# A change to a kernel

A Trainium2 kernel in raw Bass. Each change is traced through the code before it is run; then its result is given, and at the end why.

## The inputs

The reference program's inputs, by name, type and shape:

~~~text
L0_attn_x: float32 [32, 256, 128]
L0_attn_Wq: float32 [128, 128]
L0_attn_bq: float32 [128]
L0_attn_Wk: float32 [128, 128]
L0_attn_bk: float32 [128]
L0_attn_Wv: float32 [128, 128]
L0_attn_bv: float32 [128]
L0_attn_Wo: float32 [128, 128]
L0_attn_bo: float32 [128]
L0_attn_prior_lambda: float32 []
L0_ffn_gate_w: float32 [12, 128]
L0_ffn_expert_bias: float32 [12]
L0_ffn_w1: float32 [8, 256, 128]
L0_ffn_w2: float32 [8, 128, 256]
~~~

## The kernel

This version passes the check below. Parts that the changes do not touch are left out, as marked.

~~~python
from contextlib import ExitStack
import concourse.bass as bass
from concourse import mybir
F32 = mybir.dt.float32
F32R = mybir.dt.float32r
BF16 = mybir.dt.bfloat16
I32 = mybir.dt.int32
ALU = mybir.AluOpType
ACT = mybir.ActivationFunctionType
AX = mybir.AxisListType
P = 128
def wait(eng, sem, value):
    if not (isinstance(value, int) and value <= 0):
        eng.wait_ge(sem, value)
# ... lines 15 to 21 left out
def build(nc, x, wq, bq, wk, bk, wv, bv, wo, bo, lam, gate, ebias, w1, w2, ident, tri, prior, out, reach):
    N, D = x.shape
    E = gate.shape[1]
    FE = w1.shape[1] // 256
    L = prior.shape[0]
# ... lines 27 to 35 left out
    DENSE = (1, 7)
# ... lines 37 to 40 left out
    TS = max(n for _, n in SEG)
    GS = 256
    groups = [FE * n * P // GS if q in DENSE else (2 * n * P + FE * (GS - 1)) // GS for q, (_, n) in enumerate(SEG)]
# ... lines 44 to 64 left out
    ROUTED = [q for q in range(NSEG) if q not in DENSE]
# ... lines 66 to 68 left out
    chunks = [(n + 3) // 4 for n in tiles]
# ... lines 70 to 74 left out
    _, DE = counted(DENSE, [n // 2 for n in tiles])
    LB, _ = counted(DENSE, chunks)
    K0 = through(chunks)
    KB, KE = counted(ROUTED, chunks)
    H0 = through((n + 7) // 8 for n in tiles)
    OFF = [tiles[0] if q == 1 else 0 for q in range(NSEG)]
    def chunk(q, k):
        return 4 * k, min(4 * k + 4, tiles[q])
# ... lines 83 to 88 left out
    def added(b, step, q, t0, t1, each=1):
        for i, t in enumerate(range(t0, t1)):
# ... lines 91 to 96 left out
    for j in range(9):
        added(17 + j, 0, 3, 2 * j, 2 * j + 2)
    added(25, 2, 3, 18, 20)
    added(26, 0, 3, 20, 24)
    added(30, 0, 4, 12, 14)
    added(31, 0, 4, 14, 22)
    added(32, 0, 4, 22, 24)
    def plan(nxt):
        if not nxt:
            return {}
        nk = chunks[nxt]
# ... lines 108 to 118 stand in the diff
            for i, g in enumerate(groups_at):
                plans.setdefault(g, []).append((what, i))
        return plans
    BESIDE = 9
    def landed(q):
        return sum(32 * tiles[i] for i in ROUTED[NTH[q] % 2:NTH[q] + 1:2])
    assert D == P and FE * 256 == w1.shape[1] and KT == 2 and G * J == H and E == 12 and FE == 8
    ROOM = {q: (CAP[q], NTH[q] % 2) for q in ROUTED}
    xg_all = {(n, i): nc.dram_tensor(f"xg{n}_{i}", (n * GS, 2 * D), BF16).ap() for n, i in sorted(set(ROOM.values()))}
    yg_all = {(n, i): nc.dram_tensor(f"yg{n}_{i}", (n * GS + 16, D), F32).ap() for n, i in sorted(set(ROOM.values()))}
    kq_kept = nc.dram_tensor("kq_kept", (P, 4, L), BF16).ap()
    PARTS = {room: {ROOM[3]: 2, ROOM[4]: 5}.get(room, 1) for room in ROOM.values()}
    xg = {q: xg_all[ROOM[q]] for q in ROUTED}
    yg = {q: yg_all[ROOM[q]] for q in ROUTED}
    with ExitStack() as ctx:
        def sb(name, shape, dt=F32):
            return ctx.enter_context(nc.sbuf_tensor(name, shape, dt))
        def sem(name):
            return ctx.enter_context(nc.semaphore(name))
        x_all = sb("x_all", [P, TILES * D])
        big = sb("big", [P, 2 * YB * D])
        w1_f = big[:, 0:FE * 256].rearrange("p (e f) -> p e f", f=256)
        y_back = big[:].rearrange("p (t c d) -> p t c d", c=2, d=D)
# ... lines 142 to 147 stand in the diff
        tri_f = sb("tri_f", [P, P])
        tri_h = sb("tri_h", [P, P], BF16)
        ones_h = sb("ones_h", [P, P], BF16)
        zeros = sb("zeros", [P, 2 * D], BF16)
        rank = sb("rank", [P, E])
        first_slot = sb("first_slot", [P, NG])
        neg_half = sb("neg_half", [P, TS])
        stats = sb("stats", [P, TS, 6])
        meanvar = sb("meanvar", [P, TS, 2])
        var_eps = sb("var_eps", [P, TS])
        rstd = sb("rstd", [P, TS])
        xn = sb("xn", [P, XB, D])
        xs = sb("xs", [P, 2, TS, 2 * D], BF16)
        xt_f = sb("xt_f", [P, 2, 4 * P])
        logits = sb("logits", [P, TS, E])
        masked = sb("masked", [P, TS, E])
        eq = sb("eq", [P, TS, E])
        ranked = sb("ranked", [P, TS, E])
# ... lines 166 to 169 left out
        hot0 = sb("hot0", [P, TS, E])
        hot1 = sb("hot1", [P, TS, E])
        chosen = sb("chosen", [P, TS * E], BF16)
# ... lines 173 to 175 left out
        ND = max(tiles[q] for q in DENSE)
        mix = sb("mix", [P, ND, E])
# ... lines 178 to 191 left out
        base = sb("base", [P, E])
        slot_e = logits
# ... lines 194 to 238 left out
        bias_parts = sb("bias_parts", [P, 3, D], BF16)
        three_rows = sb("three_rows", [P, P], BF16)
        banks = ctx.enter_context(nc.psum_tensor("banks", [P, 8, 512], F32))
        x_in = [sem(f"x_in{s}") for s in range(HALF)]
        consts_in, w1_in, w2_in, gate_in, attn_in = (
            sem("consts_in"), sem("w1_in"), sem("w2_in"), sem("gate_in"), sem("attn_in"))
        zero_in = {k: sem(f"zero_in{k[0]}_{k[1]}") for k in xg_all}
        out_stored = sem("out_stored")
        pool_set, dve_set, pool_split, ffn_ready, tri_ready, attn_ready, attn_pool_ready = (
            sem("pool_set"), sem("dve_set"), sem("pool_split"), sem("ffn_ready"), sem("tri_ready"), sem("attn_ready"),
# ... lines 249 to 258 stand in the diff
            "up_done h_ready down_done y_ready").split()}
        scattered = [sem(f"scattered{i}") for i in range(2)]
        cols_in = [sem(f"cols_in{i}") for i in range(RX // 2)]
        y_out = [sem(f"y_out{i}") for i in range(RY // 2)]
        gathered = [sem(f"gathered{t}") for t in range(YB)]
        kq_in = [sem(f"kq_in{i}") for i in range(2)]
        kq_out = sem("kq_out")
        combined, dense_added = sem("combined"), sem("dense_added")
        A = {n: sem(f"a_{n}") for n in (
            "stats_done var_ready rstd_ready rstd_step norm_step xn_ready xn_turned xt_hi_ready xt_ready "
            "kq_done kq_hi_ready kq_ready v_done v_ready "
# ... lines 270 to 275 left out
        def tile_cols(t, n=1):
            return x_all[:, bass.ds(t * D, n * D)]
        block = ctx.enter_context(nc.Block())
        @block.sync
        def _(sp):
# ... lines 281 to 285 left out
            def clear(n, i, part=0):
                rows = xg_all[n, i].rearrange("(n p) c -> p n c", p=P)
                k = 2 * n // PARTS[n, i]
                sp.dma_start(rows[:, part * k:part * k + k, :], bc(zeros[:], 1, k)).then_inc(zero_in[n, i], 16)
# ... lines 290 to 293 left out
            sp.dma_start(ident_f[:], ident).then_inc(consts_in, 16)
            sp.dma_start(tri_f[:], tri).then_inc(consts_in, 16)
            sp.dma_start(gate_t[:], gate).then_inc(gate_in, 16)
            sp.dma_start(ebias_b[:], ebias.broadcast_to([P, E])).then_inc(gate_in, 16)
# ... lines 298 to 324 left out
            def store_y(q, g):
# ... lines 326 to 331 left out
                rows = yg[q][g * GS:(g + both) * GS, :]
                sp.dma_start(rows.rearrange("(a p j) d -> p a (j d)", a=both, p=P),
                             y_rows[:, m % RY:m % RY + both].rearrange("p a j d -> p a (j d)")
                             ).then_inc(y_out[m // 2 % (RY // 2)], 16)
            def store_out(q):
                t0, nt = SEG[q]
                if q in DENSE:
# ... lines 339 to 356 left out
            def keep_rows(b):
# ... lines 358 to 360 left out
                for part, rows in enumerate((kq_hi, kq_lo)):
                    sp.dma_start(kq_kept[:, 2 * part:2 * part + 2, :], rows[:]).then_inc(kq_out, 16)
# ... lines 363 to 399 left out
        U, Y, GR, GD, TF = (0, 1), (2, 3), 4, 5, 7
        ST, MX, PV, M = (0, 1), (2, 3, 4), 5, (6, 7)
        def MB(b):
            return PV if b < 2 else M[0]
        RB, RK = 6, 0
        @block.tensor
        def _(pe):
            def turn_tokens(q, k):
                m = K0[q] + k
                wait(pe, R["xn_ready"], m + 1)
                wait(pe, R["xtf_ready"], m)
                t0, t1 = chunk(q, k)
# ... lines 412 to 429 stand in the diff
                if q == 0:
                    pe.wait_ge(tri_ready, 1)
                pe.matmul(banks[:, RB, RK:RK + nt * E], tri_h[:], chosen[:, 0:nt * E], start=True, stop=False,
                          skip_group_check=True)
                for k in range(1, nt + 1):
                    mm = pe.matmul(banks[:, RB, RK + k * E:RK + (nt + 1) * E], ones_h[:],
                                   chosen[:, 0:(nt + 1 - k) * E], start=False, stop=k == nt, skip_group_check=True)
                mm.then_inc(R["ranked_done"], 1)
            def route(q):
# ... lines 439 to 448 stand in the diff
                count_ranks(q)
                if q == 0:
                    pe.wait_ge(ffn_ready, 1)
                    dense_up(1, 0)
                    dense_up(1, 1)
            def load_owners(q, g):
                n = min(8, groups[q] - g)
                return nc.values_load_multi_w_load_instructions(
                    owner[0:1, q % 4, g:g + n], engines=[pe.engine], min_val=0, max_val=(FE - 1) * WE,
                    skip_runtime_bounds_check_because="owner is min(FE - 1) times WE")[1]
            def up(q, g, e):
# ... lines 460 to 463 left out
                hi, lo = (x_cols[:, m // 2 % (RX // 2), part, bass.ts(m % 2, GS)] for part in range(2))
                first_layer(n, hi, lo, e)
            def first_layer(n, hi, lo, e):
                for c in range(2):
                    o = banks[:, U[n % 2], bass.ts(c, GS)]
                    w_hi = w_all[:, bass.ds(e + c * P, P)]
                    w_lo = w_all[:, bass.ds(e + 256 + c * P, P)]
                    pe.matmul(o, w_hi, hi, start=True, stop=False)
                    pe.matmul(o, w_hi, lo, start=False, stop=False)
                    mm = pe.matmul(o, w_lo, hi, start=False, stop=True)
                mm.then_inc(C["up_done"], 1)
            def dense_up(q, g):
# ... lines 476 to 478 left out
                wait(pe, C["h_ready"], n - 1)
                first_layer(n, xd_hi[:, bass.ts(g // FE, GS)], xd_lo[:, bass.ts(g // FE, GS)], g % FE * WE)
            def dense_down(q, g):
                down(q, g, g % FE * WE)
            def dense_experts(q, begun=0, nxt=None):
                for g in range(groups[q] + 2):
                    if begun <= g < groups[q]:
                        dense_up(q, g)
                    if q == 1 and g == 2:
                        pe.wait_ge(w2_in, 16)
                    if g >= 2:
# ... lines 490 to 497 stand in the diff
                m = g + (EB[q] if q not in DENSE else EE[6] if q == 7 else 0)
                if g % 2 == 0:
                    wait(pe, C["y_ready"], n - 2 if g else n - 1)
                for c in range(2):
                    w = w_all[:, bass.ds(e + 512 + 2 * c * P, 2 * P)].bitcast(F32)
                    for j in range(2):
                        o = banks[:, Y[m // 2 % 2], bass.ts(2 * (m % 2) + j, P)]
                        mm = pe.matmul(o, h_f[:, n % 4, bass.ds(c * GS + j * P, P)], w, start=c == 0 and j == 0,
                                       stop=c == 1, skip_group_check=True)
                mm.then_inc(C["down_done"], 1)
# ... lines 508 to 510 left out
            def experts(q, nxt=None, b=None, held=None):
                ng = groups[q]
                at = plan(nxt)
                begun = 0 if held is None else 2
                held = held or first_owners(q)
                for g in range(ng + 2):
                    if begun <= g < ng:
                        up(q, g, held[g])
                    if g == 1 and b is not None:
                        banks_left(b)
                    if g % 8 == 7 and g + 1 < ng:
                        held.update(zip(range(g + 1, g + 9), load_owners(q, g + 1)))
                    if 2 <= g < ng + 2:
                        down(q, g - 2, held.pop(g - 2))
                    for what, i in at.get(g, ()):
# ... lines 526 to 531 stand in the diff
                    if q == 0 and g == 1:
                        turn_tokens_of(0)
                    if q == 0 and g == 6:
                        count_ranks(2)
                    if q == 0 and g == 11:
                        pe.wait_ge(attn_pool_ready, 1)
                        pe.wait_ge(bias_ready, 1)
                        project(0)
                    if q == 0 and g == 12:
                        pe.wait_ge(R["xtf_ready"], K0[3])
                        values(0)
# ... lines 543 to 547 left out
                pe.wait_ge(A["max_done"], 16 * b + 10 if b < NBATCH else 16 * b)
                wait(pe, A["ot_ready"], b - 1)
                wait(pe, A["shift_ready"], 2 * b + 1 if b < NBATCH else 2 * b)
                wait(pe, A["x_added"], b - 1)
            def banks_back(q, nxt=None):
                pe.wait_ge(C["h_ready"], GE[q])
                pe.wait_ge(C["y_ready"], GE[q])
                if nxt:
                    pe.wait_ge(R["xtf_ready"], K0[nxt + 1])
                    pe.wait_ge(R["ranks_read"], NTH[nxt] + 1)
            pe.wait_ge(zeros_ready, 1)
# ... lines 559 to 565 stand in the diff
                wait(pe, A["x_added"], b - 3)
                for t in range(KT):
                    mm = pe.transpose(banks[:, MB(b), bass.ts(t, P)], a_xn[:, t, :], ident_f[:])
                mm.then_inc(A["xn_turned"], 1)
            def project(b):
                wait(pe, A["xt_ready"], b + 1)
                for which, w_hi, w_lo in ((0, wq_hi, wq_lo), (1, wk_hi, wk_lo)):
                    o = banks[:, MB(b), bass.ts(which, L)]
                    pe.matmul(o, w_hi[:], a_xt_hi[:], start=True, stop=False)
                    pe.matmul(o, w_hi[:], a_xt_lo[:], start=False, stop=False)
                    pe.matmul(o.rearrange("p (t c) -> p t c", t=KT), bias_parts[:, which, :], bc(three_rows[:], 1, KT),
                              start=False, stop=False)
                    mm = pe.matmul(o, w_lo[:], a_xt_hi[:], start=False, stop=True)
                mm.then_inc(A["kq_done"], 1)
            def values(b):
                wait(pe, A["xt_ready"], b + 1)
                wait(pe, A["shift_ready"], 2 * b - 1)
                for t in range(KT):
                    o = banks[:, M[1], bass.ts(t, P)]
                    pe.matmul(o, a_xt_hi[:, bass.ts(t, P)], wv_hi[:], start=True, stop=False)
                    pe.matmul(o, a_xt_hi[:, bass.ts(t, P)], wv_lo[:], start=False, stop=False)
                    mm = pe.matmul(o, a_xt_lo[:, bass.ts(t, P)], wv_hi[:], start=False, stop=True)
                mm.then_inc(A["v_done"], 1)
            def raw_half(rb, par, v, k):
                gp, qt, j = raw_tile(v)
                r, g = 32 * j, 2 * gp + k
                return pe.matmul(banks[:, MX[(16 * rb + v) % 3], bass.ts(k, L)],
                                 q_in[r:r + 32, par, g, bass.ts(qt, P)], k_op[r:r + 32, par, g, :],
                                 start=k == 0, stop=True, skip_group_check=True)
            def score_half(b, par, u, k):
                gp, kt, j = u // 8, u % 8 // 4, u % 4
                r, g = 32 * j, 2 * gp + k
                return pe.matmul(banks[:, ST[u % 2], bass.ts(k, L)], k_op[r:r + 32, par, g, bass.ts(kt, P)],
# ... lines 599 to 614 left out
            def add_band(bank, tile, r):
# ... lines 616 to 618 left out
                return pe.matmul(banks[32 * r:32 * r + 32, bank, :].rearrange("p (k c) -> p k c", k=2)[:, :, c0:c1],
                                 thirds[:], bc(band_parts[:, first:first + c1 - c0], 1, 2),
                                 start=False, stop=True, skip_group_check=True)
            def prior_to_scores(b, u0):
                for u in (u0, u0 + 1):
                    for r in range(4):
                        mm = add_band(ST[u % 2], u % 8 // 4, r)
                    mm.then_inc(A["st_done"], 1)
            def prior_to_raws(rb, v0):
                for v in (v0, v0 + 1):
                    for r in range(4):
                        mm = add_band(MX[(16 * rb + v) % 3], raw_tile(v)[1], r)
                    mm.then_inc(A["raw_done"], 1)
            def weighted(b, par, w):
# ... lines 633 to 639 left out
                for j in range(J):
                    v = v_op[:, par, kt, J * k + j].rearrange("p s c -> p (s c)")[:, bass.ds(16 * gp, 32)]
                    mm = pe.matmul(banks[32 * j:32 * j + 32, PV, bass.ts(k, L)], v,
                                   probs[:, w // 2 % 2, j, bass.ts(k, L)],
                                   start=w == 0, stop=gp == 1 and kt == 1, skip_group_check=True)
                mm.then_inc(A["pv_done"], 1)
            def turn_cols(b, par, gp):
                wait(pe, A["cols_ready"], 2 * b + gp + 1)
                o = banks[:, M[1], :].bitcast(BF16)
                for k in range(2):
                    for qt in range(KT):
                        mm = pe.transpose(o[:, bass.ts(2 * k + qt, P)],
                                          max_cols[:, gp, k, qt].rearrange("p j c -> p (j c)"), ident_h[:])
                mm.then_inc(A["cols_turned"], 1)
            def turn(b, par, ahead=True, main=True, behind=True, then=None, held=None):
                nxt = 1 - par
                for s in range(8):
# ... lines 657 to 686 left out
                    if s == 4:
                        if main:
                            weighted(b, par, 2)
                        if behind:
# ... lines 691 to 693 left out
                            for qt in range(KT):
                                for k in range(2):
                                    mm = pe.transpose(banks[:, M[1], bass.ts(2 * qt + k, P)],
                                                      ot_sb[:, k, bass.ts(qt, P)], ident_f[:])
                            mm.then_inc(A["ot_turned"], 1)
                    if s == 5:
                        if main:
                            weighted(b, par, 3)
                        if behind:
                            wait(pe, A["o_ready"], b)
                            for t in range(KT):
                                mm = pe.transpose(banks[:, M[1], bass.ts(t, P)], o_n[:, t, :], ident_f[:])
                            mm.then_inc(A["on_turned"], 1)
                    if s == 6:
                        if main:
                            weighted(b, par, 4)
                        if behind:
# ... lines 711 to 713 left out
                            for t in range(KT):
                                o = banks[:, M[0], bass.ts(t, P)]
                                pe.matmul(o, three_rows[:], bias_parts[:, 2, :], start=True, stop=False)
                                mm = pe.matmul(o, o_t[:, bass.ts(t, P)], wstage[:, 3, :], start=False, stop=True)
                            mm.then_inc(A["proj_done"], 1)
# ... lines 719 to 734 left out
            turn(-1, 1, main=False, behind=False)
            turn(0, 0, behind=False)
            held = None
            for b in range(1, NBATCH):
                if b in PHASES:
                    q, nxt = PHASES[b]
                    experts(q, nxt, b, held)
                    banks_back(q, nxt)
                then = PHASES.get(b + 1, (None,))[0]
                held = first_owners(then) if then else None
                turn(b, b % 2, ahead=b < NBATCH - 1, then=then, held=held)
            turn(NBATCH, 0, ahead=False, main=False)
            experts(6, 7)
            dense_experts(7)
        @block.scalar
        def _(act):
# ... lines 751 to 757 stand in the diff
                t0, t1 = chunk(q, k)
                turned = banks[:, TF, 0:(t1 - t0) * P]
                if q not in DENSE:
                    act.activation(xt_f[:, m % 2, 0:(t1 - t0) * P], turned, ACT.Copy).then_inc(R["xtf_ready"], 1)
                    return
                if q == 7:
# ... lines 764 to 769 stand in the diff
                nt = SEG[q][1]
                act.activation(tanh_gap[:, 0:nt], gap[:, 0:nt], ACT.Tanh, scale=0.5).then_inc(R["tanh_ready"], 1)
# ... lines 772 to 779 stand in the diff
                xt = tile_cols(SEG[q][0] + t)
                act.activation(xt, xt, ACT.Identity, bias=z_bias[:, q % 2, t:t + 1],
                               scale=z_scale[:, q % 2, t:t + 1]).then_inc(R["zero_added"], 1)
            def by_parity(ap, slots=False):
                return ap.rearrange("p (c s j) -> p c j s" if slots else "p (c j s) -> p c j s", c=2, j=2)
            def silu(q, g):
                n = GB[q] + g
                wait(act, C["up_done"], n + 1)
                wait(act, C["down_done"], n - 3)
                u, f = banks[:, U[n % 2], :], h_f[:, n % 4, :]
                if q not in DENSE:
                    u, f = by_parity(u, True), by_parity(f)
                act.activation(f, u, ACT.Silu).then_inc(C["h_ready"], 1)
            def dense_experts(q, zero=(), nxt=None):
                for g in range(groups[q] + 2):
                    if g < groups[q]:
                        silu(q, g)
                    if g == 0 and q == 1:
                        weigh(1)
                    if g == 2 and q == 1:
                        for t in range(tiles[1]):
                            add_zero_expert(1, t)
                    if g >= 3:
                        for i in zero[2 * g - 6:2 * g - 4]:
# ... lines 804 to 809 stand in the diff
                if g % 2 == 0 and g + 1 < groups[q]:
                    return
                both = g % 2 + 1
                wait(act, C["down_done"], n + 1)
                wait(act, y_out[m // 2 % (RY // 2)], 16 * (m // RY))
                first = m - g % 2
                act.activation(y_rows[:, first % RY:first % RY + both].rearrange("p a j d -> p (a j d)"),
                               banks[:, Y[m // 2 % 2], 0:both * GS], ACT.Copy).then_inc(C["y_ready"], both)
            def experts(q, nxt=None, zero=()):
                ng = groups[q]
                at = plan(nxt)
                for g in range(ng + 2):
                    if g < ng:
                        silu(q, g)
                    if 13 <= g:
                        for i in zero[g - 13:g - 12]:
                            add_zero_expert(*i)
                    if 2 <= g < ng + 2:
                        take_y(q, g - 2)
# ... lines 829 to 834 stand in the diff
                        token_cols_of(0)
                    if q == 0 and g == 5:
                        weigh(2)
                    if q == 0 and g == 11:
                        act.wait_ge(attn_ready, 1)
                        high_part(0)
                    if q == 0 and g == 14:
                        token_cols_of(1)
                    if q == 0 and g == 16:
                        high_part(1)
            wv4 = w_all[:].rearrange("p (e c) -> p e c", c=WE)
            def high_weights():
                act.wait_ge(w1_in, 16)
                act.activation(wv4[:, :, 0:256], w1_f, ACT.Copy).then_inc(high_ready, 1)
            high_weights()
            route(0)
            def token_cols_of(b):
                wait(act, A["xn_turned"], b + 1)
                wait(act, A["v_done"], b)
                act.activation(a_xt_hi[:], banks[:, MB(b), 0:L], ACT.Copy).then_inc(A["xt_hi_ready"], 1)
            def high_part(b):
                wait(act, A["kq_done"], b + 1)
                wait(act, kq_out, 32 * b)
                act.activation(kq_hi[:].rearrange("p w c -> p (w c)"), banks[:, MB(b), :],
                               ACT.Copy).then_inc(A["kq_hi_ready"], 1)
            def turn(b, par, ahead=True, main=True, behind=True, zero=None):
                for s in range(8):
                    if s == 2 and behind:
                        wait(act, A["pv_done"], 8 * b)
                        wait(act, A["ot_turned"], b - 1)
                        act.activation(ot_sb[:].rearrange("p k c -> p (k c)"),
                                       banks[:, PV, :], ACT.Copy).then_inc(A["ot_ready"], 1)
                    for u in (2 * s, 2 * s + 1):
                        if main:
# ... lines 869 to 871 left out
                            act.activation(probs[:, four % 2, u % 4, :], banks[:, ST[u % 2], :],
                                           ACT.Exp).then_inc(A["exp_done"], 1)
                    if zero:
                        q, t0, t1 = zero
                        for t in range(t0 + s * (t1 - t0) // 8, t0 + (s + 1) * (t1 - t0) // 8):
# ... lines 877 to 881 left out
                    if s == 5 and behind:
                        wait(act, A["on_turned"], b)
                        wait(act, A["proj_done"], b - 1)
                        act.activation(o_t[:], banks[:, M[1], 0:L], ACT.Copy).then_inc(A["o_ready2"], 1)
            dense_experts(1, [(0, t) for t in range(tiles[0])], 2)
            experts(0)
            turn(-1, 1, main=False, behind=False, zero=ZERO[-1])
            turn(0, 0, behind=False)
            for b in range(1, NBATCH):
                if b in PHASES:
                    experts(*PHASES[b])
                turn(b, b % 2, ahead=b < NBATCH - 1, zero=ZERO.get(b))
            turn(NBATCH, 0, ahead=False, main=False)
            experts(6, 7, [(7, t) for t in range(tiles[7])])
            dense_experts(7)
# ... lines 897 to 902 stand in the diff
            pool.memset(base[:], FAR)
            pool.memset(ones_h[:], 1.0)
            pool.iota(first_slot[:], pattern=[[GS, NG]], base=0, channel_multiplier=0,
                      allow_small_or_imprecise_dtypes=True)
            pool.iota(rank[:], pattern=[[-1, E]], base=E, channel_multiplier=0,
                      allow_small_or_imprecise_dtypes=True).then_inc(pool_set, 1)
            pool.memset(neg_half[:], -0.5)
            pool.memset(q_in[:], 0.0).then_inc(pool_set, 1)
            pool.memset(max_cols[:], 0.0)
# ... lines 912 to 917 stand in the diff
                pool.tensor_scalar(var_eps[:, half], meanvar[:, half, 1], EPS, 1.0, ALU.add,
                                   ALU.mult).then_inc(R["eps_added"], 1)
                pool.wait_ge(R["eps_added"], H0[q] + h + 1)
                pool.tensor_tensor(rstd[:, half], var_eps[:, half], neg_half[:, half],
                                   ALU.pow).then_inc(R["rstd_done"], 1)
            def token_root_all(q):
                nh = (SEG[q][1] + 7) // 8
                pool.wait_ge(R["aggr_done"], H0[q] + nh)
                whole = slice(OFF[q], OFF[q] + SEG[q][1])
                pool.tensor_scalar(var_eps[:, whole], meanvar[:, whole, 1], EPS, 1.0, ALU.add,
                                   ALU.mult).then_inc(R["eps_added"], nh)
                pool.wait_ge(R["eps_added"], H0[q] + nh)
                pool.tensor_tensor(rstd[:, whole], var_eps[:, whole], neg_half[:, whole],
                                   ALU.pow).then_inc(R["rstd_done"], nh)
# ... lines 932 to 937 left out
            def scatter_rows(q, t0, t1, paced=None):
                if t0 == 0:
                    pool.wait_ge(R["split_done"], KE[q])
# ... lines 941 to 944 left out
                for t in range(t0, t1):
                    for c in range(2):
                        pace(paced, c)
                        pool.indirect_dma_start(
                            xg[q], bass.IndirectOffsetOnAxis(slots[:, q % 4, c, t:t + 1], 0),
                            xs[:, NTH[q] % 2, t, :], None, bounds_check=CAP[q] * GS - 1,
                            oob_is_err=False).then_inc(scattered[NTH[q] % 2], 16)
            def gather_rows(q, t0, t1, paced=None):
# ... lines 953 to 955 left out
                wait(pool, combined, TB[q] + t1 - YB)
                for t in range(t0, t1):
                    for c in range(2):
                        pace(paced, c)
                        i = (TB[q] + t) % YB
                        pool.indirect_dma_start(
                            y_back[:, i, c, :], None, yg[q],
                            bass.IndirectOffsetOnAxis(slots[:, q % 4, c, t:t + 1], 0)).then_inc(gathered[i], 16)
# ... lines 964 to 977 left out
            def root(S, b, n, ve, rs, mv):
# ... lines 979 to 982 left out
                wait(pool, S["xn_ready"], b)
                pool.tensor_tensor(rs[:], ve[:], neg_half[:, 0:n], ALU.pow).then_inc(S["rstd_ready"], 1)
            def norm_apply(S, b, tile0, n, mv, rs, dst):
                wait(pool, S["var_ready"], b + 1)
                wait(pool, S["xn_turned"], b)
# ... lines 988 to 991 left out
                pool.tensor_tensor(dst[:], dst[:], bc(rs[:], 2, D), ALU.mult).then_inc(S["xn_ready"], 1)
# ... lines 993 to 997 left out
            def spread(rows, q, t0, t1, b, steps, first=0):
                n = 2 * (t1 - t0)
                normed = b + (first > 5)
                for t in range(t0, t1):
                    at = [first + (2 * (t - t0) + c) * steps // n for c in range(2)]
                    if normed * 8 + 6 <= b * 8 + at[0] and normed + 3 < NBATCH:
                        batch_norm(normed + 3)
                        normed += 1
                    same = at[0] == at[1]
                    counts = [16 * b + 2 * at[0] + (1 if same else 2), 16 * b + 2 * at[1] + 2]
                    rows(q, t, t + 1, (A["st_done"], *counts))
                if normed * 8 + 6 <= b * 8 + first + steps and normed + 3 < NBATCH:
                    batch_norm(normed + 3)
            def beside_block(rows, q, t0, t1, block, done="y_ready", root=None, over=None):
                n = 2 * (t1 - t0)
                g0, ng = over or (1, groups[block])
                halves = list(range((SEG[root][1] + 7) // 8)) if root else []
                for i, t in enumerate(range(t0, t1)):
# ... lines 1016 to 1018 left out
                    rows(q, t, t + 1, (C[done], GB[block] + after[0], GB[block] + after[1]))
# ... lines 1020 to 1033 left out
            for b, t0, t1 in ((0, 9, 12), (1, 12, 16), (2, 16, 20)):
                spread(gather_rows, 0, 4 + 2 * b, 6 + 2 * b, b, 4)
                spread(scatter_rows, 2, t0, t1, b, 4, 4)
# ... lines 1037 to 1041 left out
            for b in range(4, 15):
                t1 = t0 + (3 if b in (6, 10) else 2)
                spread(gather_rows, 2, 2 * b - 8, 2 * b - 6, b, 4)
                spread(scatter_rows, 3, t0, t1, b, 4, 4)
                t0 = t1
# ... lines 1047 to 1050 left out
            for b in range(16, 24):
                t1 = t0 + 4 - b % 2
                spread(gather_rows, 3, 2 * b - 32, 2 * b - 30, b, 4)
                spread(scatter_rows, 4, t0, t1, b, 4, 4)
                t0 = t1
# ... lines 1056 to 1075 left out
        def _(dve):
            def norm_stats(S, b, tile0, n, st, mv):
                q = next(i for i in range(HALF) if SEG[i][0] <= tile0 < SEG[i][0] + tiles[i])
                if q in DENSE:
# ... lines 1080 to 1082 left out
                wait(dve, S["stats_done"], b)
                for t in range(n):
                    i = dve.bn_stats(st[:, t, :], tile_cols(tile0 + t))
                i.then_inc(S["stats_done"], 1)
            def norm_moments(S, b, n, st, mv):
                wait(dve, S["stats_done"], b + 1)
                wait(dve, S["xn_ready"], b)
# ... lines 1090 to 1098 left out
            def token_stats(q, k):
# ... lines 1100 to 1104 left out
                for t in range(*chunk(q, k)):
                    i = dve.bn_stats(stats[:, OFF[q] + t, :], tile_cols(t0 + t))
                i.then_inc(R["stats_done"], 1)
            def token_moments(q, h):
                dve.wait_ge(R["stats_done"], min(K0[q] + 2 * h + 2, K0[q + 1]))
                wait(dve, R["xn_ready"], 0 if q == 1 else K0[q])
                for t in range(OFF[q] + 8 * h, OFF[q] + min(8 * h + 8, SEG[q][1])):
                    i = dve.bn_aggr(meanvar[:, t, :], stats[:, t, :])
                i.then_inc(R["aggr_done"], 1)
            def token_rows(q, k):
                dve.wait_ge(R["rstd_done"], H0[q] + k // 2 + 1)
                wait(dve, R["xn_turned"], 0 if q == 1 else K0[q] + max(0, k + 1 - XB // 4))
                for t in range(*chunk(q, k)):
# ... lines 1118 to 1120 left out
                i.then_inc(R["xn_ready"], 1)
            def token_split(q, k):
                if NTH[q] >= 2:
                    dve.wait_ge(scattered[NTH[q] % 2], landed(ROUTED[NTH[q] - 2]))
                dve.wait_ge(R["xn_ready"], K0[q] + k + 1)
                t0, t1 = chunk(q, k)
                four, r0 = slice(t0, t1), (OFF[q] + t0) % XB
                dve.tensor_copy(xs[:, NTH[q] % 2, four, 0:D], xn[:, r0:r0 + t1 - t0, :]).then_inc(R["hi_done"], 1)
                dve.wait_ge(R["hi_done"], KB[q] + k + 1)
                dve.tensor_tensor(xs[:, NTH[q] % 2, four, D:2 * D], xn[:, r0:r0 + t1 - t0, :], xs[:, NTH[q] % 2, four, 0:D],
                                  ALU.subtract).then_inc(R["split_done"], 1)
# ... lines 1132 to 1134 left out
            def best_expert(q):
                nt = SEG[q][1]
                dve.wait_ge(R["gate_done"], K0[q + 1])
                link(dve.tensor_tensor(logits[:, 0:nt], banks[:, GD if q in DENSE else GR, 0:nt * E].rearrange("p (t e) -> p t e", e=E),
                                       bc(ebias_b[:], 1, nt), ALU.add))
                link(dve.tensor_reduce(top0[:, 0:nt], logits[:, 0:nt], AX.X, ALU.max))
                link(dve.tensor_tensor(eq[:, 0:nt], logits[:, 0:nt], bc(top0[:, 0:nt], 2, E), ALU.is_equal))
            def best_once(q):
# ... lines 1143 to 1145 left out
                link(dve.tensor_tensor(hot0[:, 0:nt], bc(rank[:], 1, nt), bc(first0[:, 0:nt], 2, E), ALU.is_equal))
# ... lines 1147 to 1149 left out
            def next_expert(q):
                nt = SEG[q][1]
                link(dve.scalar_tensor_tensor(masked[:, 0:nt], hot0[:, 0:nt], LOWEST, logits[:, 0:nt], ALU.mult, ALU.add))
# ... lines 1153 to 1155 left out
            def next_once(q):
                nt = SEG[q][1]
                link(dve.tensor_tensor(eq[:, 0:nt], masked[:, 0:nt], bc(top1[:, 0:nt], 2, E), ALU.is_equal))
                link(dve.tensor_tensor(ranked[:, 0:nt], eq[:, 0:nt], bc(rank[:], 1, nt), ALU.mult))
                link(dve.tensor_reduce(first1[:, 0:nt], ranked[:, 0:nt], AX.X, ALU.max))
                link(dve.tensor_tensor(hot1[:, 0:nt], bc(rank[:], 1, nt), bc(first1[:, 0:nt], 2, E), ALU.is_equal))
                if q in DENSE:
                    return
                wait(dve, R["ranked_done"], NTH[q])
                dve.tensor_tensor(chosen[:, 0:nt * E].rearrange("p (t e) -> p t e", e=E), hot0[:, 0:nt], hot1[:, 0:nt],
# ... lines 1166 to 1169 left out
            def weights(q):
# ... lines 1171 to 1176 left out
                dve.scalar_tensor_tensor(z0[:, 0:nt], first0[:, 0:nt], float(E - FE), wts[:, q % 4, 0, 0:nt], ALU.is_le, ALU.mult)
                link(dve.scalar_tensor_tensor(z1[:, 0:nt], first1[:, 0:nt], float(E - FE), wts[:, q % 4, 1, 0:nt],
# ... lines 1179 to 1185 left out
            def expert_bases(q):
                nt = SEG[q][1]
                dve.wait_ge(R["ranked_done"], NTH[q] + 1)
                counts = banks[:, RB, RK + nt * E:RK + nt * E + FE]
# ... lines 1190 to 1198 left out
            def slot_owners(q):
# ... lines 1200 to 1203 left out
                dve.tensor_tensor(slot_e[:, 0:nt], banks[:, RB, RK:RK + nt * E].rearrange("p (t e) -> p t e", e=E),
# ... lines 1205 to 1218 left out
            def all_moments(q):
                for k in range(chunks[q]):
                    token_stats(q, k)
                    if k % 2 == 1 or k == chunks[q] - 1:
                        token_moments(q, k // 2)
            def all_rows(q):
                for k in range(chunks[q]):
# ... lines 1226 to 1230 left out
            def all_splits(q):
                for k in range(chunks[q]):
# ... lines 1233 to 1238 left out
            def dense_low(q, k):
                t0, t1 = chunk(q, k)
                m = K0[q] + k
                dve.wait_ge(R["xtf_ready"], m + 1)
                dve.tensor_tensor(xd_lo[:, t0 * P:t1 * P], xt_f[:, m % 2, 0:(t1 - t0) * P], xd_hi[:, t0 * P:t1 * P],
                                  ALU.subtract).then_inc(R["low_ready"], 1)
            def mixture(q):
                nt = tiles[q]
                dve.tensor_tensor(pick0[:, 0:nt], hot0[:, 0:nt], bc(wts[:, q % 4, 0, 0:nt], 2, E), ALU.mult)
                link(dve.tensor_tensor(pick1[:, 0:nt], hot1[:, 0:nt], bc(wts[:, q % 4, 1, 0:nt], 2, E), ALU.mult))
                dve.tensor_tensor(mix[:, 0:nt], pick0[:, 0:nt], pick1[:, 0:nt], ALU.add).then_inc(R["mix_ready"], 1)
                dve.wait_ge(R["mix_ready"], DENSE.index(q) + 1)
            def dense_sums(q, g):
# ... lines 1252 to 1256 left out
                for i in range(2):
                    for j in range(2):
                        t = g // FE * 2 + j
                        xt = tile_cols(SEG[q][0] + t)
                        y = dve.scalar_tensor_tensor(xt, banks[:, Y[m // 2 % 2], bass.ts(2 * i + j, P)],
# ... lines 1262 to 1268 left out
            def dense_experts(q, nxt=None):
                after = {p: ((5, 12 + p),) for p in range(8)}
                after.update((p, ((6, p - 8),)) for p in range(8, 12))
                for g in range(groups[q] + 3):
                    if nxt and BESIDE - 1 <= g < BESIDE + chunks[nxt] - 1:
                        k = g - BESIDE + 1
                        if k >= 4:
                            token_split(nxt, k - 4)
                            dve.wait_ge(R["split_done"], KB[nxt] + k - 3)
# ... lines 1278 to 1295 left out
            def experts(q, nxt=None):
                ng = groups[q]
                at = plan(nxt)
                between = (2, 3, 4, 5, 8, 11, 12, 13, 14, 15, 16, 17)
                fine = nxt in (3, 4, 5, 6)
                for g in range(max(ng, *at, 0) + 1):
                    for what, i in at.get(g, ()):
                        if what == "stats":
                            token_stats(nxt, i)
                        if what == "moments":
                            token_moments(nxt, i)
                        if what == "norm":
                            token_norm(nxt, i)
                        if what == "rows":
                            token_rows(nxt, i)
                        if what == "split":
                            token_split(nxt, i)
                        if what == "first" and not fine:
                            first_choice(nxt)
                        if what == "first" and fine:
                            (best_expert, best_once)[i](nxt)
                        if what == "second" and not fine:
                            second_choice(nxt)
                        if what == "second" and fine:
                            (next_expert, next_once)[i](nxt)
                        if what == "weights":
                            weights(nxt)
                        if what == "bases":
                            expert_bases(nxt)
                        if what == "slots" and not fine:
                            token_slots(nxt)
                        if what == "slots" and fine:
                            (slot_owners, slot_picks)[i](nxt)
                        if what == "low":
                            dense_low(nxt, i)
                        if what == "mix":
# ... lines 1332 to 1344 left out
            def key_constants():
                iv = ident_f[:].rearrange("p (j c) -> p j c", c=32)
# ... lines 1347 to 1349 left out
            def bias_constants():
                done(dve.tensor_reduce(thirds_f[:], ident_f[0:96, :].rearrange("p (j c) -> p c j", c=32), AX.X, ALU.add))
# ... lines 1352 to 1374 left out
            def maxima(b, v):
# ... lines 1376 to 1379 left out
                dve.tensor_reduce(row_max[:, gp, :, qt, j], banks[:, MX[(16 * b + v) % 3], :].rearrange("p (k c) -> p k c", k=2),
# ... lines 1381 to 1390 left out
            def merge(b, par, gp):
# ... lines 1392 to 1395 left out
                dve.tensor_tensor(q_op[:, two, :].rearrange("p g c -> p (g c)"),
                                  banks[:, M[1], :].bitcast(BF16)[:, 0:2 * L],
                                  q_in[:, par, two, :].rearrange("p g c -> p (g c)"), ALU.add).then_inc(A["shift_ready"], 1)
            def take_values(b):
                wait(dve, A["v_done"], b + 1)
                dve.tensor_tensor(v_op[:, b % 2, :, :, 0:3:2, 0:HD],
                                  banks[:, M[1], 0:KT * D].rearrange("p (t h s d) -> p t h s d", t=KT, s=2, d=HD),
                                  bc(bv_b[:].rearrange("p (h s d) -> p h s d", s=2, d=HD), 1, KT),
                                  ALU.add).then_inc(A["v_ready"], 1)
            def token_low(b):
                wait(dve, A["xt_hi_ready"], b + 1)
                dve.tensor_tensor(a_xt_lo[:], banks[:, MB(b), 0:L], a_xt_hi[:], ALU.subtract).then_inc(A["xt_ready"], 1)
            def low_part_of(b):
                wait(dve, A["kq_hi_ready"], b + 1)
                dve.tensor_tensor(kq_lo[:].rearrange("p w c -> p (w c)"), banks[:, MB(b), :],
                                  kq_hi[:].rearrange("p w c -> p (w c)"), ALU.subtract).then_inc(A["kq_ready"], 1)
            def turn(b, par, ahead=True, main=True, behind=True):
                nxt = 1 - par
                for s in range(8):
# ... lines 1415 to 1434 left out
                    if s == 4 and behind:
                        wait(dve, A["ot_turned"], b)
                        wait(dve, A["on_turned"], b - 1)
                        ov = banks[:, M[1], :].rearrange("p (q h c) -> p q h c", q=KT, c=16)
# ... lines 1439 to 1451 left out
                    if s == 7 and behind:
# ... lines 1453 to 1455 left out
                        dve.tensor_tensor(xt, banks[:, M[0], 0:KT * D], xt,
# ... lines 1457 to 1465 left out
            dve.wait_ge(gate_in, 32)
            dve.wait_ge(pool_set, 2)
            dve.tensor_copy(ident_h[:], ident_f[:])
# ... lines 1469 to 1498 left out
            turn(-1, 1, main=False, behind=False)
            turn(0, 0, behind=False)
            for b in range(1, NBATCH):
                if b in PHASES:
                    experts(*PHASES[b])
                turn(b, b % 2, ahead=b < NBATCH - 1)
            turn(NBATCH, 0, ahead=False, main=False)
# ... lines 1506 to 1509 left out
def kernel(**inputs):
# ... lines 1511 to 1516 left out
    B, L, D = x.shape
# ... lines 1518 to 1528 left out
    arrays = {
# ... lines 1530 to 1535 left out
        "gate": f32("L0_ffn_gate_w").T,
# ... lines 1537 to 1552 left out
~~~

## The check

Each version is built for the chip and then run in the instruction-level simulator with its race detector on. The run must end, and the outputs must be finite and agree with the reference within bounds. A version can fail by a data race, a semaphore race, a deadlock, NaN or inf, wrong values, a read of memory that it has not written, or a refusal by the build. The simulator fills memory that was never written with NaN and refuses most reads of bytes that still belong to an earlier tile.

## Change 1, to the kernel above

~~~diff
--- before.py
+++ after.py
@@ -108,11 +108,12 @@
         at = {"stats": range(nk), "moments": [min(2 * h + 1, nk - 1) for h in range((nk + 1) // 2)],
               "rows": [3 + 2 * k for k in range(nk)], "split": [4 + 2 * k for k in range(nk)],
               "turn": [6 + 2 * k for k in range(nk)], "gate": [7 + 2 * k for k in range(nk)],
+              "logits": [8 + 2 * k for k in range(nk)],
               "first": (2 * nk + 6, 2 * nk + 7), "second": (2 * nk + 8, 2 * nk + 9),
               "ranks": (2 * nk + 11,), "weigh": (2 * nk + 11,), "weights": (2 * nk + 11,), "bases": (2 * nk + 12,),
               "slots": (2 * nk + 13, 2 * nk + 14)}
         if nxt in DENSE:
-            at = {"stats": (0, 0), "moments": (0,), "rows": (3, 4), "turn": (5, 6), "gate": (6, 7), "low": (7, 8),
+            at = {"stats": (0, 0), "moments": (0,), "rows": (3, 4), "turn": (5, 6), "gate": (6, 7), "logits": (7, 8), "low": (7, 8),
                   "first": (8,), "second": (9,), "weigh": (10,), "weights": (11,), "mix": (12,)}
         plans = {}
         for what, groups_at in at.items():
@@ -142,6 +143,8 @@
         probs = sb("probs", [P, 2, J, 2 * L])
         w_all = sb("w_all", [P, FE * WE], BF16)
         gate_t = sb("gate_t", [P, E])
+        gate_p = sb("gate_p", [P, 32])
+        lines = sb("lines", [P, 2, P])
         ebias_b = sb("ebias_b", [P, E])
         ident_f = sb("ident_f", [P, P])
         ident_h = sb("ident_h", [P, P], BF16)
@@ -249,10 +252,11 @@
             sem("attn_pool_ready"))
         high_ready = sem("high_ready")
         zeros_ready = sem("zeros_ready")
+        gate_ready = sem("gate_ready")
         bias_ready = sem("bias_ready")
         waits_met = sem("waits_met")
         R = {n: sem(f"r_{n}") for n in (
-            "stats_done aggr_done eps_added rstd_done xn_ready xn_turned xtf_ready gate_done hi_done split_done "
+            "stats_done aggr_done eps_added rstd_done xn_ready xn_turned xtf_ready lines_done lines_ready gate_done hi_done split_done "
             "step gap_ready tanh_ready weights_ready chosen_ready ranked_done ranks_read "
             "owners_ready slots_ready zero_ready zero_added low_ready mix_ready").split()}
         C = {n: sem(f"c_{n}") for n in (
@@ -412,18 +416,28 @@
                 for t in range(t1 - t0):
                     mm = pe.transpose(banks[:, TF, bass.ts(t, P)], xn[:, (OFF[q] + t0 + t) % XB, :], ident_f[:])
                 mm.then_inc(R["xn_turned"], 1)
-            def gate_logits(q, k):
+            def gate_lines(q, k):
                 m = K0[q] + k
                 wait(pe, R["xtf_ready"], m + 1)
                 if k == 0 and q not in DENSE:
                     wait(pe, R["ranks_read"], NTH[q])
+                if k:
+                    wait(pe, R["lines_ready"], m)
                 if q == 7:
                     pe.wait_ge(A["ot_ready"], NBATCH)
                 t0, t1 = chunk(q, k)
                 for t in range(t1 - t0):
-                    mm = pe.matmul(banks[:, GD if q in DENSE else GR, bass.ts(t0 + t, E)], xt_f[:, m % 2, bass.ts(t, P)], gate_t[:],
-                                   start=True, stop=True)
-                mm.then_inc(R["gate_done"], 1)
+                    mm = pe.matmul(banks[32 * t:32 * t + 32, GD if q in DENSE else GR, 3 * P:4 * P], gate_p[:],
+                                   xt_f[:, m % 2, bass.ts(t, P)], start=True, stop=True)
+                mm.then_inc(R["lines_done"], 1)
+            def gate_logits(q, k):
+                m = K0[q] + k
+                wait(pe, R["lines_ready"], m + 1)
+                t0, t1 = chunk(q, k)
+                n = t1 - t0
+                picked = ident_f[0:32 * n, 0:32 * n].rearrange("p (t e) -> p t e", e=32)[:, :, 0:E]
+                pe.matmul(banks[:, GD if q in DENSE else GR, t0 * E:t1 * E].rearrange("p (t e) -> p t e", e=E),
+                          lines[0:32 * n, m % 2, :], picked, start=True, stop=True).then_inc(R["gate_done"], 1)
             def count_ranks(q):
                 nt = SEG[q][1]
                 wait(pe, R["chosen_ready"], NTH[q] + 1)
@@ -439,10 +453,16 @@
                 nk = chunks[q]
                 for k in range(nk):
                     turn_tokens(q, k)
+                    if k >= 2:
+                        gate_logits(q, k - 2)
                     if k >= 1:
-                        gate_logits(q, k - 1)
+                        gate_lines(q, k - 1)
                 if q == 0:
                     turn_tokens(1, 0)
+                gate_logits(q, nk - 2)
+                gate_lines(q, nk - 1)
+                if q == 0:
+                    gate_lines(1, 0)
                 gate_logits(q, nk - 1)
                 if q == 0:
                     gate_logits(1, 0)
@@ -490,8 +510,10 @@
                         dense_down(q, g - 2)
                     if nxt and BESIDE <= g < BESIDE + chunks[nxt]:
                         turn_tokens(nxt, g - BESIDE)
+                    if nxt and BESIDE + 1 < g <= BESIDE + chunks[nxt] + 1:
+                        gate_logits(nxt, g - BESIDE - 2)
                     if nxt and BESIDE < g <= BESIDE + chunks[nxt]:
-                        gate_logits(nxt, g - BESIDE - 1)
+                        gate_lines(nxt, g - BESIDE - 1)
             def down(q, g, e):
                 n = GB[q] + g
                 wait(pe, C["h_ready"], n + 1)
@@ -526,6 +548,8 @@
                         if what == "turn":
                             turn_tokens(nxt, i)
                         if what == "gate":
+                            gate_lines(nxt, i)
+                        if what == "logits":
                             gate_logits(nxt, i)
                         if what == "ranks":
                             count_ranks(nxt)
@@ -559,7 +583,7 @@
             for _ in range(80):
                 pe.matmul(banks[:, U[0], 0:2 * D], zeros[:, 0:P], zeros[:], start=True, stop=True)
             pe.wait_ge(consts_in, 32)
-            pe.wait_ge(gate_in, 32)
+            pe.wait_ge(gate_ready, 1)
             def turn_tokens_of(b):
                 wait(pe, A["xn_ready"], b + 1)
                 wait(pe, A["kq_ready"], b)
@@ -751,7 +775,7 @@
             def token_cols(q, k):
                 m = K0[q] + k
                 wait(act, R["xn_turned"], m + 1)
-                wait(act, R["gate_done"], m - 1)
+                wait(act, R["lines_done"], m - 1)
                 read = [d for d in DENSE if K0[d] <= m - 2 < K0[d + 1]]
                 if read:
                     act.wait_ge(R["low_ready"], LB[read[0]] + m - 1 - K0[read[0]])
@@ -764,6 +788,13 @@
                     act.wait_ge(C["up_done"], GE[1])
                 act.activation(xt_f[:, m % 2, 0:(t1 - t0) * P], turned, ACT.Copy)
                 act.activation(xd_hi[:, t0 * P:t1 * P], turned, ACT.Copy).then_inc(R["xtf_ready"], 1)
+            def token_lines(q, k):
+                m = K0[q] + k
+                wait(act, R["lines_done"], m + 1)
+                wait(act, R["gate_done"], m - 1)
+                n = 32 * (chunk(q, k)[1] - chunk(q, k)[0])
+                act.activation(lines[0:n, m % 2, :], banks[0:n, GD if q in DENSE else GR, 3 * P:4 * P],
+                               ACT.Copy).then_inc(R["lines_ready"], 1)
             def weigh(q):
                 wait(act, R["gap_ready"], q + 1)
                 wait(act, R["weights_ready"], q)
@@ -772,8 +803,13 @@
             def route(q):
                 for k in range(chunks[q]):
                     token_cols(q, k)
+                    if k >= 1:
+                        token_lines(q, k - 1)
                 if q == 0:
                     token_cols(1, 0)
+                token_lines(q, chunks[q] - 1)
+                if q == 0:
+                    token_lines(1, 0)
                 weigh(q)
             def add_zero_expert(q, t):
                 wait(act, R["zero_ready"], q + 1)
@@ -804,6 +840,8 @@
                             add_zero_expert(*i)
                     if nxt and BESIDE <= g < BESIDE + chunks[nxt]:
                         token_cols(nxt, g - BESIDE)
+                    if nxt and BESIDE < g <= BESIDE + chunks[nxt]:
+                        token_lines(nxt, g - BESIDE - 1)
             def take_y(q, g):
                 n = GB[q] + g
                 m = EB[q] + g
@@ -829,6 +867,8 @@
                     for what, i in at.get(g, ()):
                         if what == "turn":
                             token_cols(nxt, i)
+                        if what == "gate":
+                            token_lines(nxt, i)
                         if what == "weigh":
                             weigh(nxt)
                     if q == 0 and g == 1:
@@ -897,6 +937,7 @@
         @block.gpsimd
         def _(pool):
             pool.memset(zeros[:], 0.0).then_inc(zeros_ready, 1)
+            pool.memset(gate_p[:], 0.0)
             pool.memset(scan0[:], 0.0)
             pool.memset(scan1[:], 0.0)
             pool.memset(scan2[:], 0.0)
@@ -912,6 +953,8 @@
             pool.memset(v_op[:], 0.0).then_inc(pool_set, 1)
             pool.wait_ge(pool_set, 3)
             pool.memset(v_op[:, :, :, :, 0:3:2, HD:HD + 1], 1.0)
+            pool.wait_ge(gate_in, 32)
+            pool.tensor_copy(gate_p[:, 0:E], gate_t[:]).then_inc(gate_ready, 1)
             def token_root(q, h):
                 pool.wait_ge(R["aggr_done"], H0[q] + h + 1)
                 half = slice(OFF[q] + 8 * h, OFF[q] + min(8 * h + 8, SEG[q][1]))
~~~

### Trace

1. Hunks in order.
- `plan`: "logits" at 8+2k for routed segments, (7, 8) for dense.
- SBUF: `gate_p` [P,32] and `lines` [P,2,P], both fp32.
- Semaphores: `gate_ready`, `lines_done`, `lines_ready`.
- PE: `gate_lines` writes bank GR(4) or GD(5), columns 384:512, partitions 32t. `gate_logits` now multiplies `lines` by a picked identity into columns t0\*E.
- PE `route`, `dense_experts` and `experts` get new call orders. The start wait becomes `gate_ready`.
- ACT: `token_cols` waits on `lines_done`. `token_lines` copies PSUM to `lines`, called in `route`, `dense_experts` and `experts`.
- Pool: memset of `gate_p`, wait on `gate_in`, copy, `gate_ready`.

2. SBUF growth is 128 B + 1024 B = 1152 B per partition. The total cannot be formed from the printed lines.

3. Is `gate_p` complete before PE reads it? The memset of all 32 columns comes before the Pool instructions that raise `pool_set`, and `pool.wait_ge(pool_set, 3)` stands before the copy. Each Pool core serves the same 16 partitions in both instructions. `pool.wait_ge(gate_in, 32)` covers the load of `gate_t`. PE waits `gate_ready` 1, from the copy. `ident_f` is covered by `consts_in` 32. Closed.

4. Arithmetic. `gate_lines` has stationary `gate_p` (K=128, 32 columns) and moving `xt_f` (128 columns), so partition 32t+e holds logit e of tile t. The output starts at 0/32/64/96, legal column tiles. For n=4, `picked` is [128, 4, 12] with a one at (32t+e, t, e). The product is [token, t, e], which is the old layout. For n=2, K is 64 and `token_lines` writes exactly partitions 0:64. Rows e ≥ 12 are zeros from the memset. Values hold.

5. Columns. 28 tiles × 12 = 336, below 384, so logits and lines share no bytes. Each matmul is start and stop; `start=True` clears written-bits of the bank but not data, and no group is open. Nothing is lost.

6. Buffer reuse. `xt_f[m%2]` is rewritten by `token_cols` after `lines_done` ≥ m-1, so lines m-2 have been computed; the DVE reader keeps its `low_ready` wait. `lines[m%2]` is rewritten after `gate_done` ≥ m-1, so logits m-2 have finished. Both are closed by those waits.

7. PE `route(0)`, bank 4. Trip k=1: turn 1, lines 0. Trip k=2: turn 2, logits 0 (waits `lines_ready` 1), lines 1 (waits `lines_ready` 1). After lines k the next PE write of bank 4 is logits k, which waits for ACT's read of lines k. At the end: turn(1,0), logits nk-2, lines nk-1, then lines(1,0) in bank 5, then logits nk-1 and logits(1,0), each behind its `lines_ready`. The bank is never written by PE during an ACT read.

8. Could `route` hang? ACT runs cols k (needs `lines_done` k-1, meaning lines k-2), then lines k-1 (needs `gate_done` k-2, meaning logits k-3). PE has issued both before lines k-1. At the end ACT `token_cols(1,0)` needs lines nk-2, already issued; `token_lines(1,0)` needs logits nk-2, issued before lines(1,0). No cycle.

9. `dense_experts(1, 2)`. At g=9 PE turns 0; at g=10 turn 1, lines 0; at g=11 turn 2, logits 0, lines 1. Same order as `route`, logits k-1 ahead of lines k. For segment 2, the scatters end at tile 24; with 6 chunks the last logits come at g=16. The count of groups of segment 1 is on left-out lines, so the range limit is not decided here.

10. Routed plan in `experts`. Gate k is at 7+2k, logits k at 8+2k, gate k+1 at 9+2k. Logits k wait `lines_ready`, and lines k+1 come after. Bank 4 is quiet whenever ACT reads it. The first lines of a segment also wait `ranks_read`. Logits end at 2nk+6, where "first" starts with its own `gate_done` wait.

11. Dense plan, `experts(6, 7)`. "gate" is (6, 7) and "logits" (7, 8). `plans.setdefault(g, []).append((what, i))` follows dict order, so at g=7 the list has ("gate", 1) before ("logits", 0). Is that the same order as above? No: here lines 1 come before logits 0. Let K=K0[7].
- PE g=6: `gate_lines(7,0)`, `lines_done` K+1.
- ACT g=6: `token_lines(7,0)`, `lines_ready` K+1.
- PE g=7: `gate_lines(7,1)` waits `lines_ready` ≥ K+1, writes bank 5 columns 384:512, raises `lines_done` to K+2.
- PE g=7, next in that list: `gate_logits(7,0)` waits `lines_ready` ≥ K+1, already met, and writes bank 5 columns 0:48 over all 128 partitions.
- ACT g=7: `token_lines(7,1)` waits `lines_done` ≥ K+2 and `gate_done` ≥ m-1 = K, then reads bank 5 columns 384:512.

12. Does anything order ACT's read of lines 1 with PE's logits 0? `gate_done` ≥ K counts only logits of earlier segments; logits 0 of segment 7 would make K+1. In the other direction, PE would need `lines_ready` K+2, which only logits 1 waits for. The `xtf_ready` and `ot_ready` waits precede both. So the two are unordered, and they share bank 5 and quadrants 0 upward. The Trainium skill, in its PSUM page, says TensorE writing and ScalarE reading one bank × quadrant together raise `PSUM_COLLISION`, disjoint columns included, and that guarding must go by bank rather than address.

13. Is the overlap real in time? `lines_done` rises as the last line matmul completes, which releases ACT, and the logits matmul is directly behind it in PE's queue with its wait already met. The two are released by the same moment. A detector that goes only by bytes would miss it, as the columns are disjoint.

14. Does segment 7 reach this path? The pair (6, 7) for "gate" needs two chunks, and `experts(6, 7, ...)` appears on PE and ACT. Yes. Step 8's freedom from deadlock holds there too: PE's lines 1 need only lines 0 to have been copied.

15. Weighing: values, SBUF reuse and progress hold. One fault remains, the unordered PE write and ACT read of bank 5 at g=7 of `experts(6, 7)`. The forecast is a data race of the PSUM bank kind; the chief doubt is whether the detector compares banks or bytes.

Verdict before the run: it fails with a data race (chance of passing: 27 in 100).

### Result

The version failed with a data race.

~~~text
PsumBankConflict: PSUM bank conflict (core 0): Activation READ(banks) and the earlier PE WRITE(banks) both use PSUM bank 5, partitions 0-31, and nothing orders them: the earlier instruction is PE instruction #10410 and engine Activation is only synchronized with PE instructions through #10409.
Prior Instruction I-20575 :  PE Matmult wait:S[r_lines_ready]>=32 out=[dt.float32@banks_set+2560:[[4096, 128], [1, 48]]] in=[dt.float32@ident_f_set:[[128, 128], [32, 4], [1, 12]], dt.float32@lines_set+128:[[256, 128], [1, 128]]] start_tensor_calc=True stop_tensor_calc=True tile_size=(128, 128) tile_position=(0, 0)  update:S[r_gate_done]++1
Current Instruction I-24491 : ACT Activation wait:S[r_gate_done]>=31 out=[dt.float32@lines_set:[[256, 64], [1, 128]]] in=[dt.float32@banks_set+2944:[[4096, 64], [1, 128]], 0, 1, 0] func=ActivationFunctionType.Copy  update:S[r_lines_ready]++1
~~~

## Trying a fix

Step 11 found it: the PE write with `r_lines_ready>=32` is `gate_logits(7, 0)` (m 31, `banks` offset 2560); the Activation read with `r_gate_done>=31` is `token_lines(7, 1)` (m 32, offset 2944). Activation is synchronized through PE #10409, the write is #10410.

~~~diff
--- before.py
+++ after.py
@@ -114,5 +114,5 @@
               "slots": (2 * nk + 13, 2 * nk + 14)}
         if nxt in DENSE:
-            at = {"stats": (0, 0), "moments": (0,), "rows": (3, 4), "turn": (5, 6), "gate": (6, 7), "logits": (7, 8), "low": (7, 8),
+            at = {"stats": (0, 0), "moments": (0,), "rows": (3, 4), "turn": (5, 6), "logits": (7, 8), "gate": (6, 7), "low": (7, 8),
                   "first": (8,), "second": (9,), "weigh": (10,), "weights": (11,), "mix": (12,)}
         plans = {}
~~~

At g=7 PE now issues `gate_logits(7, 0)` before `gate_lines(7, 1)`, so the `lines_done` that Activation awaits follows both writes. Both need only `lines_ready` 32, raised by the copy at g=6, so no cycle appears. `gate_logits(7, 1)` stays at g=8 behind `lines_ready` 33. No count or space changes, and routed plans keep their order. The remaining risk is a later fault in segment 7 that this one hid. Chance of passing: 92 in 100.

The patched version passed the check.

The pass confirms that issuing logits 0 before lines 1 removes the conflict, and no later fault of segment 7 shows; the patched version was not run on a chip. It cures the fault and gives up no part of the change. "Both need only `lines_ready` 32" holds for logits 0; lines 1 also wait on `xtf_ready` 33 and `ot_ready`. Raising `gate_done` to `m` in `token_lines` for segment 7 is another place, not tried.

## Why change 1 failed

The rule that decides the case is in the Trainium skill's PSUM page: accesses by two engines conflict by bank and quadrant, whatever the columns. Before the change ACT did not read the gate's bank in this path. The TensorE page says matmuls complete in program order, so the existing `lines_done` wait now covers both writes. On a chip an overlap would raise `PSUM_COLLISION` and mostly give the colliding reader wrong data (not run).

The trace in hindsight. Steps 11 and 12 decided it and hold: the list order at g=7, then a `gate_done` wait that counts only earlier segments. The open doubt of steps 13 and 15, whether the detector compares banks or bytes, is settled: it names bank 5 although columns 0:48 and 384:512 are disjoint. Steps 2 and 9 left the SBUF total and the group count of segment 1 to lines not printed. The patched version, which differs only in the plan's order, shows that neither fails the check. Step 14's "need only lines 0 to have been copied" leaves out the `xtf_ready` and `ot_ready` waits of lines 1; its conclusion that no deadlock follows stands.

To carry over. When a change makes a second engine read or write a PSUM bank that TensorE keeps writing, list in issue order the TensorE writes to the same bank and quadrants after the one that engine waits for, up to the first that is ordered behind its access, disjoint columns included. Where the order comes from a plan, read the order of entries that fall on the same step.
